# A change to a kernel

A Trainium2 kernel in raw Bass. Each change is traced through the code before it is run; then its result is given, and at the end why.

## The inputs

From the reference program:

~~~python
kernel_name = 'mk_cond_seq_d4_seqx_r2_28f49e'
~~~

The reference program's inputs, by name, type and shape:

~~~text
x: float32 [8, 512, 512]
cond_2048: float32 [8, 1024]
cond_1024: float32 [8, 512]
mask_BxS_ik0: int32 [8, 512]
mask_BxSx1_fk1: float32 [8, 512, 1]
mask_BxS_ff1: float32 [8, 512]
L0_cond_norm_scale: float32 [512]
L0_cond_norm_bias: float32 [512]
L0_cond_Wq: float32 [512, 512]
L0_cond_bq: float32 [512]
L0_cond_Wk: float32 [512, 512]
L0_cond_bk: float32 [512]
L0_cond_Wv: float32 [512, 512]
L0_cond_bv: float32 [512]
L0_cond_film_emb_W: float32 [1024, 1024]
L0_cond_film_emb_b: float32 [1024]
L0_cond_film_norm_scale: float32 [512]
L0_cond_film_norm_bias: float32 [512]
L0_cond_film_out_W: float32 [512, 512]
L0_cond_film_out_b: float32 [512]
L1_cond_ln_w: float32 [512]
L1_cond_ln_b: float32 [512]
L1_cond_Wq: float32 [512, 512]
L1_cond_bq: float32 [512]
L1_cond_Wk: float32 [512, 512]
L1_cond_bk: float32 [512]
L1_cond_Wv: float32 [512, 512]
L1_cond_bv: float32 [512]
L1_cond_W_emb: float32 [1024, 1024]
L1_cond_b_emb: float32 [1024]
L1_cond_ln2_w: float32 [512]
L1_cond_ln2_b: float32 [512]
L1_cond_W_out: float32 [512, 512]
L1_cond_b_out: float32 [512]
L2_cond_norm_w: float32 [512]
L2_cond_norm_b: float32 [512]
L2_cond_q_w: float32 [512, 512]
L2_cond_q_b: float32 [512]
L2_cond_k_w: float32 [512, 512]
L2_cond_k_b: float32 [512]
L2_cond_v_w: float32 [512, 512]
L2_cond_v_b: float32 [512]
L2_cond_emb_w: float32 [1024, 1024]
L2_cond_emb_b: float32 [1024]
L2_cond_sb_norm_w: float32 [512]
L2_cond_sb_norm_b: float32 [512]
L2_cond_out_w: float32 [512, 512]
L2_cond_out_b: float32 [512]
L3_cond_norm1_g: float32 [512]
L3_cond_norm1_b: float32 [512]
L3_cond_norm2_g: float32 [512]
L3_cond_norm2_b: float32 [512]
L3_cond_Wx: float32 [1024, 512]
L3_cond_bx: float32 [1024]
L3_cond_Wz: float32 [1024, 512]
L3_cond_bz: float32 [1024]
L3_cond_Wf: float32 [512, 1024]
L3_cond_bf: float32 [512]
L3_cond_Wada: float32 [1536, 1024]
L3_cond_bada: float32 [1536]
L3_cond_Wc1: float32 [1024, 1024]
L3_cond_bc1: float32 [1024]
L3_cond_Wc2: float32 [1024, 1024]
L3_cond_bc2: float32 [1024]
L3_cond_Wdbc1: float32 [96, 1024]
L3_cond_Wdt1: float32 [1024, 64]
L3_cond_bdt1: float32 [1024]
L3_cond_Alog1: float32 [1024, 16]
L3_cond_Dp1: float32 [1024]
L3_cond_Wdbc2: float32 [96, 1024]
L3_cond_Wdt2: float32 [1024, 64]
L3_cond_bdt2: float32 [1024]
L3_cond_Alog2: float32 [1024, 16]
L3_cond_Dp2: float32 [1024]
~~~

## The kernel

This version passes the check below. Parts that the changes do not touch are left out, as marked.

~~~python
import concourse.bass as bass
from concourse import mybir
from contextlib import ExitStack
F32 = mybir.dt.float32
I32 = mybir.dt.int32
ALU = mybir.AluOpType
ACT = mybir.ActivationFunctionType
AX = mybir.AxisListType
P = 128
B = 8
T = 512
D = 512
# ... lines 13 to 15 left out
TT = T // P
DT = D // P
ET = E // P
EPS = 1e-5
NEG = -1.0e30
SP_CAP = 40.0
NW, NB, BQ, BK, FS, FH, N2W, N2B = range(8)
# ... lines 23 to 26 left out
        for name, n, engine in plan:
            self.first[name] = len(self.by)
            self.by += [engine] * n
        for engine in set(self.by):
            self.per[engine] = self.by.count(engine)
        self.n = len(self.by)
    def full(self, b, name, k=0):
        return (b + 1) * self.n + self.first[name] + k + 1
    def drained(self, b, name, k=0):
        at = self.first[name] + k
        engine = self.by[at]
        return engine, (b + 1) * self.per[engine] + self.by[: at + 1].count(engine)
    def before(self, b, name, k, ring):
        at = self.first[name] + k - ring
# ... lines 41 to 43 left out
        engine = self.by[at + self.n]
        return engine, b * self.per[engine] + self.by[: at + self.n + 1].count(engine)
def absent(stages, eng, semaphore, by, b, first, n=1):
    plan = stages.plan
    at = [i[0] for i in plan].index(first)
    count = lambda part: sum(k for _, k, engine in part if by in ("pe", engine))
    if not count(plan[at:at + n]):
        return
    before = (b + 1) * count(plan) + count(plan[:at])
# ... lines 53 to 55 left out
class LayerSemaphores:
    def __init__(self, nc):
        self.nc, self.held = nc, []
    def take(self, name):
        self.held.append(self.nc.alloc_semaphore(name=name))
        return self.held[-1]
# ... lines 62 to 67 left out
        sb = lambda n, s, t=F32: ctx.enter_context(nc.sbuf_tensor("pro_" + n, s, t))
        sem = lambda n: sems.take("pro_" + n)
        cond = sb("cond", [B, E])
        ident = sb("ident", [P, P])
        silu_t = sb("silu_t", [P, ET, B])
        w_mod = [sb(f"w_mod{i}", [P, ET, 512]) for i in range(2)]
        cols = sb("cols", [P, 3, 8 * DT])
# ... lines 75 to 79 left out
        rows = [sb(f"rows{i}", [B, 512]) for i in range(2)]
# ... lines 81 to 90 left out
        full, drained, mod_step, ada_ready = sem("full"), sem("drained"), sem("mod_step"), sem("ada_ready")
# ... lines 92 to 131 left out
            def _(act):
                act.wait_ge(loaded, 96)
                act.activation(cond[:, :], cond[:, :], ACT.Silu).then_inc(silu_ready, 1)
                for i in range(2 * ET):
                    act.wait_ge(tile_full, i + 1)
                    if i >= 2:
                        act.wait_ge(stored[i % 2], 16 * (i // 2))
                    act.activation(wz_tile[i % 2][:, :], banks[6 + i % 2][:, :], ACT.Copy).then_inc(tile_ready, 1)
# ... lines 140 to 163 left out
                def turn(i):
                    pe.wait_ge(fused_ready, i + 1)
                    if i >= 2:
                        pe.wait_ge(tile_ready, i - 1)
                    for k in range(DT):
                        last = pe.transpose(banks[6 + i % 2][:, k * P:(k + 1) * P],
                                            wz_all[i // ET][:, i % ET, k * P:(k + 1) * P], ident[:, :])
                    last.then_inc(tile_full, 1)
# ... lines 172 to 275 left out
def attention_layer(nc, sems, d, mod_all, banks, layer, x_in, x_out):
    H = (16, 8, 16)[layer]
    dh = D // H
# ... lines 279 to 289 left out
        return banks[(4 if name in ("V", "YT", "K", "Q") else 0) + k]
    pre = f"l{layer}_"
    HG = 4
    NG = H // HG
    UNITS = TT * H
    with ExitStack() as ctx:
        sb = lambda n, s, t=F32: ctx.enter_context(nc.sbuf_tensor(pre + n, s, t))
        sem = lambda n: sems.take(pre + n)
        w = [sb(f"w{i}", [P, DT, D]) for i in range(4)]
        cols = sb("cols", [P, 8 * DT])
        rows = sb("rows", [P, 3, D])
        ident = sb("ident", [P, P])
        block_mask = sb("block_mask", [P, P])
        minus_half = sb("minus_half", [P, TT])
        keep_in = sb("keep_in", [P, B * TT], I32 if layer == 0 else F32)
        keep = sb("keep", [P, B * TT])
        mask_in = [sb(f"mask_in{j}", [P, T], I32 if layer == 0 else F32) for j in range(2)]
        mask_add = sb("mask_add", [P, T])
        x = [sb(f"x{j}", [P, TT, D]) for j in range(2)]
        out = [sb(f"out{j}", [P, TT, D]) for j in range(2)]
        xn = sb("xn", [P, TT, D])
        xn_t = sb("xn_t", [P, DT, T])
        k_t = sb("k_t", [P, DT, T])
        v_tm = sb("v_tm", [P, TT, D])
        q_t = sb("q_t", [P, DT, T])
        stats = sb("stats", [P, TT, 6])
        mv = sb("mv", [P, TT, 2])
        rstd = sb("rstd", [P, TT])
        y_stats = sb("y_stats", [P, TT, 6])
        y_mv = sb("y_mv", [P, TT, 2])
        y_rstd = sb("y_rstd", [P, TT])
# ... lines 321 to 323 left out
        q_sum = sb("q_sum", [P, TT, H])
        if linear:
            k_tm, q_tm, y = (sb(n, [P, TT, D]) for n in ("k_tm", "q_tm", "y"))
            h_t = sb("h_t", [P, DT, T])
            attn = sb("attn", [P, DT, P])
        else:
            prob = sb("prob", [P, 2 * HG, T])
            prob_t = sb("prob_t", [P, 2, HG, TT, T])
            y_t = sb("y_t", [P, DT, T])
            y, h_t = prob[:, 0:TT, :], prob[:, TT:2 * TT, :]
            s_max = sb("s_max", [P, TT * H])
        const_loaded, const_ready, passed = sem("const_loaded"), sem("const_ready"), sem("passed")
        half_ready = sem("half_ready")
        w_ready = [sem(f"w_ready{i}") for i in range(4)]
        x_loaded = [sem(f"x_loaded{j}") for j in range(2)]
        mask_loaded = [sem(f"mask_loaded{j}") for j in range(2)]
        x_stored = [sem(f"x_stored{j}") for j in range(2)]
        psum_full = sem("psum_full")
        drained = {"act": sem("act_drained"), "dve": sem("dve_drained")}
        mask_ready, stats_ready, mv_ready = sem("mask_ready"), sem("stats_ready"), sem("mv_ready")
        var_ready, rstd_ready, xn_ready, xb_ready = sem("var_ready"), sem("rstd_ready"), sem("xn_ready"), sem("xb_ready")
# ... lines 345 to 347 left out
        q_sum_ready, v_ready, out_ready = sem("q_sum_ready"), sem("v_ready"), sem("out_ready")
        y_stats_ready, y_mv_ready, y_var_ready = sem("y_stats_ready"), sem("y_mv_ready"), sem("y_var_ready")
        y_rstd_ready, yn_ready = sem("y_rstd_ready"), sem("yn_ready")
        s_full, s_drained, p_ready = sem("s_full"), sem("s_drained"), sem("p_ready")
        pt_full, pt_ready, pv_done, y_drained = sem("pt_full"), sem("pt_ready"), sem("pv_done"), sem("y_drained")
# ... lines 353 to 366 left out
        def wait_drained(b, name, k):
            engine, count = st.drained(b, name, k)
            return drained[engine], count
# ... lines 370 to 393 left out
            def scores(g):
                quad, t = g // TT, g % TT
                for i in range(HG):
                    if g > 0:
                        pe.wait_ge(s_drained, b * UNITS + g * HG + i - HG + 1)
                    head = slice(dh * i, dh * (i + 1))
                    pe.matmul(banks[i][:, :], q_t[head, quad, t * P:(t + 1) * P], k_t[head, quad, :],
                              start=True, stop=True).then_inc(s_full, 1)
# ... lines 402 to 409 left out
            def values(quad):
                pe.wait_ge(pt_ready, b * UNITS + (quad + 1) * TT * HG)
                if quad >= 2:
                    pe.wait_ge(y_drained, b * DT + quad - 1)
                for m in range(TT):
                    for i in range(HG):
                        h = quad * HG + i
                        last = pe.matmul(banks[6 + quad % 2][dh * i:dh * (i + 1), :], v_tm[:, m, h * dh:(h + 1) * dh],
                                         prob_t[:, quad % 2, i, m, :], start=(m == 0), stop=(m == TT - 1))
                last.then_inc(pv_done, 1)
# ... lines 420 to 433 left out
            def exps(g):
                for i in range(HG):
                    u = g * HG + i
                    act.wait_ge(s_drained, b * UNITS + u + 1)
                    h = (g // TT) * HG + i
                    act.activation(prob[:, u % (2 * HG), :], prob[:, u % (2 * HG), :], ACT.Exp, scale=-1.0,
                                   bias=s_max[:, u:u + 1],
                                   accum_out=q_sum[:, g % TT, h:h + 1]).then_inc(p_ready, 1)
# ... lines 442 to 444 left out
            def scores(g):
                for i in range(HG):
                    u = g * HG + i
                    dve.wait_ge(s_full, b * UNITS + u + 1)
                    if u >= 2 * HG:
                        dve.wait_ge(pt_full, b * UNITS + u - 2 * HG + 1)
                    dve.sem_inc(passed, 1)
                    dve.tensor_tensor_reduce(out=prob[:, u % (2 * HG), :], in0=banks[i][:, :],
                                             in1=mask_add[:, :], op0=ALU.add, op1=ALU.min, scale=-1.0,
                                             scalar=3.0e38, accum_out=s_max[:, u:u + 1]).then_inc(s_drained, 1)
            def y_copy(quad):
                dve.wait_ge(pv_done, b * NG + quad + 1)
                dve.tensor_copy(y_t[:, quad, :], banks[6 + quad % 2][:, :]).then_inc(y_drained, 1)
# ... lines 458 to 481 left out
        with nc.Block() as block:
# ... lines 483 to 492 left out
                def load(b, j):
                    sp.dma_start(x[j][:, :, :], x_in[b].rearrange("(t p) n -> p t n", p=P)).then_inc(x_loaded[j], 16)
                    sp.dma_start(mask_in[j][:, :], d[f"mask{layer}"][b].broadcast_to([P, T])).then_inc(mask_loaded[j], 16)
# ... lines 496 to 523 left out
                def norms(b, pair, j):
                    pool.wait_ge(mv_ready, (b + 1) * TT)
                    pool.sem_inc(passed, 1)
                    pool.tensor_scalar(rstd[:, :], mv[:, :, 1], EPS, 0.0, ALU.add, ALU.add).then_inc(var_ready, 1)
                    pool.wait_ge(var_ready, b + 1)
                    pool.tensor_tensor(rstd[:, :], rstd[:, :], minus_half[:, :], ALU.pow).then_inc(rstd_ready, 1)
                    pool.wait_ge(x_stored[j], pair * 16 + 16)
                    pool.sem_inc(passed, 1)
                    pool.wait_ge(xn_ready, (b + 1) * TT)
                    pool.tensor_tensor(out[j][:, :, :], x[j][:, :, :],
                                       rows[:, 2, :].unsqueeze(1).broadcast_to([P, TT, D]), ALU.add
                                       ).then_inc(xb_ready, 1)
# ... lines 536 to 549 left out
                def drain(b, name, k, out, func, **kw):
                    act.wait_ge(psum_full, st.full(b, name, k))
                    act.activation(out, bank_of(name, k)[:, :], func, **kw).then_inc(drained["act"], 1)
# ... lines 553 to 671 left out
            def _(dve):
# ... lines 673 to 679 left out
                col = lambda v, k: cols[:, v * DT + k:v * DT + k + 1]
                def norm_stats(b, src, out, agg, stats_sem, agg_sem):
                    for t in range(TT):
                        dve.bn_stats(out[:, t, :], src[:, t, :]).then_inc(stats_sem, 1)
                    for t in range(TT):
                        dve.wait_ge(stats_sem, b * TT + t + 1)
                        dve.sem_inc(passed, 1)
                        dve.bn_aggr(agg[:, t, :], out[:, t, :]).then_inc(agg_sem, 1)
                def mask(b, pair, j):
                    dve.wait_ge(mask_loaded[j], pair * 16 + 16)
                    if layer == 0:
                        dve.tensor_scalar(mask_add[:, :], mask_in[j][:, :], 1.0, NEG, ALU.is_equal, ALU.mult
                                          ).then_inc(mask_ready, 1)
                    else:
                        dve.tensor_scalar(mask_add[:, :], mask_in[j][:, :], 1.0, 1.0e6, ALU.subtract, ALU.mult
                                          ).then_inc(mask_ready, 1)
                def norms(b, pair, j):
                    if linear:
                        mask(b, pair, j)
                    dve.wait_ge(x_loaded[j], pair * 16 + 16)
                    norm_stats(b, x[j], stats, mv, stats_ready, mv_ready)
                    dve.wait_ge(rstd_ready, b + 1)
                    if not isinstance(b, int) or b > 0:
                        dve.wait_ge(psum_full, st.full(b - 2, "T", DT - 1))
                    for t in range(TT):
                        dve.tensor_scalar(xn[:, t, :], x[j][:, t, :], mv[:, t, 0:1], rstd[:, t:t + 1],
                                          ALU.subtract, ALU.mult).then_inc(xn_ready, 1)
# ... lines 707 to 710 left out
                        dve.scalar_tensor_tensor(k_t[:, k, :], bank_of("K", k)[:, :], col(BK, k), mask_add[:, :],
                                                 ALU.add, ALU.add).then_inc(drained["dve"], 1)
# ... lines 713 to 720 left out
                        dve.tensor_tensor(q_tm[:, t, :], bank_of("Q", t)[:, :], rows[:, 0, :], ALU.add
                                          ).then_inc(drained["dve"], 1)
# ... lines 723 to 728 left out
                def body(b, pair, j, last):
# ... lines 730 to 743 left out
                        dve.tensor_tensor(v_tm[:, t, :], bank_of("V", t)[:, :], rows[:, 1, :], ALU.add
                                          ).then_inc(drained["dve"], 1)
# ... lines 746 to 748 left out
                    if linear:
# ... lines 750 to 754 left out
                        dve.wait_ge(q_sum_ready, 2 * b + 1)
                        dve.reciprocal(q_sum[:, :, :], q_sum[:, :, :]).then_inc(q_sum_ready, 1)
                        for g in range(DT):
                            dve.wait_ge(psum_full, st.full(b, "A", g))
                            if layer == 0:
                                ins = dve.tensor_tensor(attn[:, g, :], bank_of("A", g)[:, 0:P], block_mask[:, :],
                                                        ALU.mult)
                            else:
                                ins = dve.scalar_tensor_tensor(attn[:, g, :], bank_of("A", g)[:, 0:P],
                                                               k_sum[:, g:g + 1], block_mask[:, :], ALU.mult, ALU.mult)
                            ins.then_inc(drained["dve"], 1)
                        dve.wait_ge(q_sum_ready, 2 * b + 2)
                        for t in range(TT):
                            dve.wait_ge(psum_full, st.full(b, "Y", t))
                            dve.tensor_tensor(y[:, t, :].rearrange("p (h e) -> p h e", e=dh),
                                              bank_of("Y", t)[:, :].rearrange("p (h e) -> p h e", e=dh),
                                              q_sum[:, t, :].unsqueeze(2).broadcast_to([P, H, dh]), ALU.mult
                                              ).then_inc(drained["dve"], 1)
                        dve.wait_ge(*wait_drained(b, "Y", TT - 1))
                    else:
                        dve.wait_ge(mask_ready, b + 2)
                        attention_dve(dve, b)
                    norm_stats(b, y, y_stats, y_mv, y_stats_ready, y_mv_ready)
                    dve.wait_ge(y_rstd_ready, b + 1)
                    for t in range(TT):
                        dve.tensor_scalar(y[:, t, :], y[:, t, :], y_mv[:, t, 0:1], y_rstd[:, t:t + 1],
                                          ALU.subtract, ALU.mult).then_inc(yn_ready, 1)
                    if last:
                        absent(st, dve, drained["dve"], "dve", b, "T", 2)
                        absent(st, dve, drained["dve"], "dve", b, "Q", 1)
                    elif linear:
                        next_k(b)
                        next_q(b)
                    dve.wait_ge(xb_ready, b + 1)
                    for t in range(TT):
                        dve.wait_ge(psum_full, st.full(b, "O", t))
                        dve.tensor_tensor(out[j][:, t, :], bank_of("O", t)[:, :], out[j][:, t, :], ALU.add
                                          ).then_inc(drained["dve"], 1)
                    dve.wait_ge(*wait_drained(b, "O", TT - 1))
                    dve.sem_inc(out_ready, TT)
                first = [i[0] for i in plan].index("T")
                absent(st, dve, drained["dve"], "dve", -1, plan[0][0], first)
                norms(0, 0, 0)
                if linear:
                    next_k(-1)
# ... lines 800 to 805 stand in the diff
        sem = lambda n: sems.take("fr_" + n)
        two = range(2)
        ident = sb("ident", [P, P])
        wx = sb("wx", [P, DT, E])
        w_dbc = sb("w_dbc", [P, 2, DT, 96])
        b_bias = sb("b_bias", [P, 2, 96])
        c_bias = sb("c_bias", [R + N, 2])
        bf_row = sb("bf_row", [P, D])
        minus_half = sb("minus_half", [P, TT])
        x = [sb(f"x{j}", [P, TT, D]) for j in two]
        ada = [sb(f"ada{j}", [P, 3, D]) for j in two]
        xs = [sb(f"xs{j}", [P, TT, D]) for j in two]
        xn = [sb(f"xn{j}", [P, TT, D]) for j in two]
        resid = sb("resid", [P, TT, D])
        xn_t = [sb(f"xn_t{j}", [P, DT, T]) for j in two]
        mx = sb("mx", [P, ET, T])
        dbc = [sb(f"dbc{s}", [R + N, T]) for s in two]
        b_tm = sb("b_tm", [P, TT, 2, N])
        stats = sb("stats", [P, TT, 6])
        mv = sb("mv", [P, TT, 2])
        rstd = sb("rstd", [P, TT])
# ... lines 827 to 829 left out
        cols = mod_all["ssm_cols"]
        const_loaded, half_ready = sem("const_loaded"), sem("half_ready")
        x_loaded, ada_loaded = [sem(f"x_loaded{j}") for j in two], [sem(f"ada_loaded{j}") for j in two]
        stats_ready, mv_ready, var_ready, rstd_ready = sem("stats"), sem("mv"), sem("var"), sem("rstd")
        stats2_ready, mv2_ready, var2_ready, rstd2_ready = sem("stats2"), sem("mv2"), sem("var2"), sem("rstd2")
        norm_ready, scale_ready, xs_ready, xn_ready = sem("norm"), sem("scale"), sem("xs"), sem("xn")
# ... lines 836 to 840 left out
        with nc.Block() as block:
            @block.sync
            def _(sp):
                sp.dma_start(ident[:, :], d["ident"]).then_inc(const_loaded, 16)
                sp.dma_start(b_bias[:, :, :].rearrange("p s n -> p (s n)"), d["dbc_bias_d"].broadcast_to([P, 192])
                             ).then_inc(const_loaded, 16)
                for s in range(2):
                    sp.dma_start(c_bias[:, s:s + 1], d["dbc_bias_d"][:, s * 96:s * 96 + R + N].rearrange("o n -> n o")
                                 ).then_inc(const_loaded, 16)
                sp.dma_start(bf_row[:, :], d["bf_row"].broadcast_to([P, D])).then_inc(const_loaded, 16)
                sp.dma_start(w_dbc[:, :, :, :].rearrange("p s k n -> p (s k n)"), d["wdbc_d"]).then_inc(const_loaded, 16)
                def load(b):
                    sp.dma_start(x[b % 2][:, :, :], x_in[b].rearrange("(t p) n -> p t n", p=P)
                                 ).then_inc(x_loaded[b % 2], 16)
                    sp.dma_start(ada[b % 2][:, :, :].rearrange("p r n -> p (r n)"),
                                 d["ada_d"][b:b + 1, :].broadcast_to([P, 3 * D])).then_inc(ada_loaded[b % 2], 16)
# ... lines 857 to 885 left out
            def _(pool):
# ... lines 887 to 894 left out
                def residual(b):
                    rows = lambda row: row.unsqueeze(1).broadcast_to([P, TT, D])
# ... lines 897 to 912 left out
            def _(act):
                act.wait_ge(const_loaded, 7 * 16)
                for b in range(B):
                    for k in range(DT):
                        act.wait_ge(t_full, b * DT + k + 1)
                        if k == 0 and b >= 2:
                            act.wait_ge(xn_stored, (b - 1) * 16)
                        act.activation(xn_t[b % 2][:, k, :], banks[k % 2], ACT.Identity, scale=cols[:, G2 + k:G2 + k + 1],
                                       bias=cols[:, B2 + k:B2 + k + 1]).then_inc(t_drained, 1)
                    for m in range(ET):
                        act.wait_ge(mx_full, b * ET + m + 1)
                        if m == 0 and b >= 1:
                            act.wait_ge(mx_stored, b * 32)
                        act.activation(mx[:, m, :], banks[6 + m % 2], ACT.Silu, bias=cols[:, BX + m:BX + m + 1]
                                       ).then_inc(mx_ready, 1)
            @block.tensor
            def _(pe):
# ... lines 930 to 965 left out
            def _(dve):
# ... lines 967 to 1018 left out
def scan_layer(nc, sems, d, mod_all, wide, x_out):
# ... lines 1020 to 1026 left out
    with ExitStack() as ctx:
        sb = lambda n, s: ctx.enter_context(nc.sbuf_tensor("sc_" + n, s, F32))
        sem = lambda n: sems.take("sc_" + n)
        two = range(2)
        ident = sb("ident", [P, P])
# ... lines 1032 to 1039 left out
        xn_t = sb("xn_t", [P, DT, T])
# ... lines 1041 to 1058 left out
        cols, bzc = mod_all["ssm_cols"], mod_all["bzc"]
# ... lines 1060 to 1062 left out
        const_loaded, const_ready, cap_ready = sem("const_loaded"), sem("const_ready"), sem("cap_ready")
# ... lines 1064 to 1071 left out
        z_full, z_direct, du_ready, turned, du_t_ready = sem("z_full"), sem("z_direct"), sem("du_ready"), sem("turned"), sem("du_t_ready")
# ... lines 1073 to 1075 left out
        o_full, o_drained, out_ready = sem("o_full"), sem("o_drained"), sem("out_ready")
        with nc.Block() as block:
# ... lines 1078 to 1296 left out
            def _(pe):
# ... lines 1298 to 1324 left out
                def turn(slot):
                    pe.wait_ge(du_ready, slot + 1)
                    for k in range(4):
                        last = pe.transpose(s_bank[:, k * P:(k + 1) * P], du[:, k::4], ident[:, :])
                    last.then_inc(turned, 1)
                def inputs(chunk):
# ... lines 1331 to 1338 left out
                    for k in range(4):
                        for i in range(2):
                            rows = slice(i * 64, (i + 1) * 64)
# ... lines 1342 to 1348 left out
                def sums(quad, h):
# ... lines 1350 to 1354 left out
                    for i in range(2):
                        n = 2 * h + i
                        for g in range(2):
                            to = (g + i) % 2
                            ins = pe.matmul(acc[g][to * 64:(to + 1) * 64, :], half[g * 64:(g + 1) * 64, :],
# ... lines 1360 to 1411 left out
            def _(dve):
# ... lines 1413 to 1449 left out
                def scans(chunk):
                    slot, quad = chunk // 8, chunk // 2
                    s = slot // 8 % 2
                    order = slice(None, None, -1 if s else 1)
# ... lines 1454 to 1457 left out
                    for i in range(2):
                        step = chunk * 2 + i
                        dve.wait_ge(decay_ready, step + 1)
                        dve.tensor_tensor_scan(state[quad % STATES][:, step % 4, order], decay[step % DECAYS][:, order],
                                               pair[:, i, order], 0.0, ALU.mult, ALU.add).then_inc(scanned, 1)
# ... lines 1463 to 1480 left out
def program(nc, d, out):
    with ExitStack() as ctx:
        wide = [ctx.enter_context(nc.psum_tensor(f"wide{i}", [P, 1024], F32)) for i in range(4)]
        banks = [wide[i // 2][:, (i % 2) * 512:(i % 2 + 1) * 512] for i in range(8)]
        sb = lambda n, s: ctx.enter_context(nc.sbuf_tensor(n, s, F32))
        mod_all = {"gain": sb("gain", [P, 3, DT, B]), "shift": sb("shift", [P, 3, DT, B]),
                   "ssm_cols": sb("ssm_cols", [P, 72]), "bzc": sb("bzc", [P, 16])}
        d = dict(d)
        for name, shape in (("wz_tiles", [2 * ET, P, D]), ("wdbc_d", [P, 2 * DT * 96]), ("dbc_bias_d", [1, 192]),
                            ("ada_d", [B, 3 * D]), ("x1", [B, T, D]), ("x2", [B, T, D]), ("x3", [B, T, D]),
                            ("resid_d", [B, T, D]), ("xn_d", [B, P, DT * T]), ("mx_d", [B, ET, P, T]),
                            ("dlt_d", [B, 2, R, T]), ("c_d", [B, 2, N, T]), ("b_d", [B, T, 2 * N])):
            d[name] = nc.dram_tensor(name, shape, F32, kind="Internal").ap()
        cols_loaded = ctx.enter_context(nc.semaphore("cols_loaded"))
        with nc.Block() as block:
            @block.sync
            def _(sp):
                sp.dma_start(mod_all["ssm_cols"][:, :], d["ssm_cols"]).then_inc(cols_loaded, 16)
                sp.wait_ge(cols_loaded, 16)
        sems = LayerSemaphores(nc)
        prologue(nc, sems, d, mod_all, banks)
        sems.clear()
        attention_layer(nc, sems, d, mod_all, banks, 0, d["x"], d["x1"])
# ... lines 1504 to 1510 stand in the diff
        scan_layer(nc, sems, d, mod_all, wide, out)
def kernel(**inputs):
    import numpy as np
    import concourse.bacc as bacc
    from concourse.bass_utils import run_bass_kernel_spmd
    v = {k: np.asarray(a) for k, a in inputs.items()}
    col = lambda a: a.reshape(-1, P).T
    layers = [
        dict(n="L0_cond_", nw="norm_scale", nb="norm_bias", wq="Wq", wk="Wk", wv="Wv", wo="film_out_W", bq="bq",
             bk="bk", bv="bv", bo="film_out_b", mw="film_emb_W", mb="film_emb_b", n2w="film_norm_scale",
             n2b="film_norm_bias"),
        dict(n="L1_cond_", nw="ln_w", nb="ln_b", wq="Wq", wk="Wk", wv="Wv", wo="W_out", bq="bq", bk="bk", bv="bv",
             bo="b_out", mw="W_emb", mb="b_emb", n2w="ln2_w", n2b="ln2_b"),
        dict(n="L2_cond_", nw="norm_w", nb="norm_b", wq="q_w", wk="k_w", wv="v_w", wo="out_w", bq="q_b", bk="k_b",
             bv="v_b", bo="out_b", mw="emb_w", mb="emb_b", n2w="sb_norm_w", n2b="sb_norm_b"),
# ... lines 1526 to 1528 left out
    arrays = {
        "x": v["x"],
        "cond": v["cond_2048"],
        "ident": np.eye(P, dtype=np.float32),
        "block_masks": np.stack([np.kron(np.eye(P // w), np.ones((w, w))) for w in (32, 64)], 1).astype(np.float32),
        "att_w": np.stack([np.stack([g(l, k) for k in ("wq", "wk", "wv", "wo")]) for l in layers]),
        "mod_w": np.stack([g(l, "mw") for l in layers]),
        "att_cols": np.stack([np.concatenate([col(a) for a in (g(l, "nw"), g(l, "nb"), g(l, "bq"), g(l, "bk"),
                                                               g(l, "mb")[:D], g(l, "mb")[D:], g(l, "n2w"),
# ... lines 1538 to 1568 left out
~~~

## The check

Each version is built for the chip and then run in the instruction-level simulator with its race detector on. The run must end, and the outputs must be finite and agree with the reference within bounds. A version can fail by a data race, a semaphore race, a deadlock, NaN or inf, wrong values, a read of memory that it has not written, or a refusal by the build. The simulator fills memory that was never written with NaN and refuses most reads of bytes that still belong to an earlier tile. The race detector takes semaphore waits and drains, with what follows from them, as order. Queue order serves between TensorE's matmuls and transposes, except in the row-tile case below; on another engine it does not order a compute instruction's write after an earlier compute instruction's read, whatever the distance. It also counts as data races, when nothing orders them, two engines on one PSUM bank and 32-partition quadrant, reads included; two matmuls from different row tiles of one tiling mode into one bank and quadrant; and two Pool instructions in which different Q7 cores both read or both write the same 16 partitions, the cores being counted from each operand's start partition. A wait on an engine's compute instruction covers its earlier compute instructions. Most reads of SBUF or PSUM bytes last written under another tensor's name are refused, padding included.

## Change 1, to the kernel above

~~~diff
--- before.py
+++ after.py
@@ -800,6 +800,424 @@
                     next_q(-1)
                 absent(st, dve, drained["dve"], "dve", -1, "O", 1)
                 batches(dve, body)
+def softmax_layer(nc, sems, d, mod_all, banks, x_in, x_out):
+    layer, H = 2, 16
+    dh = D // H
+    HG = 4
+    GROUPS = (H // HG) * TT
+    STEPS = B * GROUPS
+    PT_RING = 2
+    ENGINE = {"YT": "dve", "T": "act", "K": "act", "TY": "act", "Q": "act", "O": "dve", "V": "dve"}
+    s_banks, t_banks, v_bank, f_bank = banks[0:4], banks[4:6], banks[6], banks[7]
+    order = [(name, 0, k) for name in ("T", "K", "Q", "V") for k in range(4)]
+    start, slots = len(order), {}
+    for b in range(B):
+        around = [("YT", b - 1), ("T", b + 1), ("K", b + 1), ("TY", b - 1), ("Q", b + 1), ("O", b - 1), ("V", b + 1)]
+        mine = [(name, c, k) for name, c in around for k in range(4)]
+        for i, part in enumerate(mine):
+            if 0 <= part[1] < B:
+                at = 2 + i * 2 * (GROUPS - 1) // len(mine)
+                slots.setdefault((b * GROUPS + at // 2, at % 2), []).append(part)
+                order.append(part)
+    order += [(name, B - 1, k) for name in ("YT", "TY", "O") for k in range(4)]
+    place = {part: i for i, part in enumerate(order)}
+    def full(name, b, k):
+        return place[name, b, k] + 1
+    def drained_count(at):
+        engine = ENGINE[order[at][0]]
+        return engine, sum(ENGINE[p[0]] == engine for p in order[:at + 1])
+    with ExitStack() as ctx:
+        sb = lambda n, s: ctx.enter_context(nc.sbuf_tensor("l2_" + n, s, F32))
+        sem = lambda n: sems.take("l2_" + n)
+        two = range(2)
+        w = [sb(f"w{i}", [P, DT, D]) for i in range(4)]
+        cols = sb("cols", [P, 8 * DT])
+        rows = sb("rows", [P, 2, D])
+        ident = sb("ident", [P, P])
+        minus_half = sb("minus_half", [P, TT])
+        keep = sb("keep", [P, B * TT])
+        mask_in = sb("mask_in", [P, T])
+        mask_add = [sb(f"mask_add{j}", [P, T]) for j in two]
+        x = sb("x", [P, TT, D])
+        out = [sb(f"out{j}", [P, TT, D]) for j in two]
+        xn = sb("xn", [P, TT, D])
+        xn_t = sb("xn_t", [P, DT, T])
+        k_t = [sb(f"k_t{j}", [P, DT, T]) for j in two]
+        q_t = [sb(f"q_t{j}", [P, DT, T]) for j in two]
+        v_tm = [sb(f"v_tm{j}", [P, TT, D]) for j in two]
+        prob = sb("prob", [P, 2 * HG, T])
+        prob_t = sb("prob_t", [P, PT_RING, HG, TT * P])
+        y_t = sb("y_t", [P, DT, T])
+        y = sb("y", [P, TT, D])
+        h_t = sb("h_t", [P, DT, T])
+        s_max = sb("s_max", [P, 2 * HG])
+        q_sum = [sb(f"q_sum{j}", [P, TT, H]) for j in two]
+        stats = sb("stats", [P, TT, 6])
+        mv = sb("mv", [P, TT, 2])
+        rstd = sb("rstd", [P, TT])
+        y_stats = sb("y_stats", [P, TT, 6])
+        y_mv = sb("y_mv", [P, TT, 2])
+        y_rstd = sb("y_rstd", [P, TT])
+        const_loaded, half_ready = sem("const_loaded"), sem("half_ready")
+        w_ready = [sem(f"w_ready{i}") for i in range(4)]
+        x_loaded, mask_loaded = sem("x_loaded"), sem("mask_loaded")
+        x_stored = [sem(f"x_stored{j}") for j in two]
+        f_full, drained = sem("f_full"), {"act": sem("f_act"), "dve": sem("f_dve")}
+        s_full, s_drained, p_ready, pt_full = sem("s_full"), sem("s_drained"), sem("p_ready"), sem("pt_full")
+        pt_ready = [sem("pt_dve"), sem("pt_act")]
+        pv_done, y_drained = sem("pv_done"), sem("y_drained")
+        mask_ready, stats_ready, mv_ready, var_ready = sem("mask_ready"), sem("stats"), sem("mv"), sem("var")
+        rstd_ready, xn_ready, xb_ready, v_ready = sem("rstd"), sem("xn"), sem("xb"), sem("v_ready")
+        y_stats_ready, y_mv_ready, y_var_ready = sem("y_stats"), sem("y_mv"), sem("y_var")
+        y_rstd_ready, yn_ready, q_sum_ready, out_ready = sem("y_rstd"), sem("yn"), sem("q_sum"), sem("out_ready")
+        def wait_drained(eng, name, b, k):
+            engine, count = drained_count(place[name, b, k])
+            eng.wait_ge(drained[engine], count)
+        with nc.Block() as block:
+            @block.sync
+            def _(sp):
+                sp.dma_start(cols[:, :], d["att_cols"][:, layer, :]).then_inc(const_loaded, 16)
+                sp.dma_start(rows[:, :, :].rearrange("p r n -> p (r n)"),
+                             d["att_rows"][layer:layer + 1, D:3 * D].broadcast_to([P, 2 * D])).then_inc(const_loaded, 16)
+                sp.dma_start(ident[:, :], d["ident"]).then_inc(const_loaded, 16)
+                sp.dma_start(keep[:, :], d["mask2_t"]).then_inc(const_loaded, 16)
+                def load(b):
+                    sp.dma_start(x[:, :, :], x_in[b].rearrange("(t p) n -> p t n", p=P)).then_inc(x_loaded, 16)
+                def load_mask(b):
+                    sp.dma_start(mask_in[:, :], d["mask2"][b].broadcast_to([P, T])).then_inc(mask_loaded, 16)
+                load(0)
+                load_mask(0)
+                for i in (1, 0, 2):
+                    sp.dma_start(w[i][:, :, :], d["att_w"][layer, i].rearrange("(k p) n -> p k n", p=P)
+                                 ).then_inc(w_ready[i], 16)
+                sp.wait_ge(xb_ready, 1)
+                load(1)
+                sp.dma_start(w[3][:, :, :], d["att_w"][layer, 3].rearrange("(k p) n -> p k n", p=P)
+                             ).then_inc(w_ready[3], 16)
+                for b in range(B):
+                    if b + 1 < B:
+                        sp.wait_ge(mask_ready, b + 1)
+                        load_mask(b + 1)
+                    if b >= 1:
+                        sp.wait_ge(out_ready, b * TT)
+                        sp.dma_start(x_out[b - 1].rearrange("(t p) n -> p t n", p=P), out[(b - 1) % 2][:, :, :]
+                                     ).then_inc(x_stored[(b - 1) % 2], 16)
+                    if b + 2 < B:
+                        sp.wait_ge(xb_ready, b + 2)
+                        load(b + 2)
+                sp.wait_ge(out_ready, B * TT)
+                sp.dma_start(x_out[B - 1].rearrange("(t p) n -> p t n", p=P), out[(B - 1) % 2][:, :, :]
+                             ).then_inc(x_stored[(B - 1) % 2], 16)
+                for j in range(2):
+                    sp.wait_ge(x_stored[j], B // 2 * 16)
+            @block.gpsimd
+            def _(pool):
+                pool.memset(minus_half[:, :], -0.5).then_inc(half_ready, 1)
+                pool.wait_ge(half_ready, 1)
+                pool.wait_ge(const_loaded, 4 * 16)
+                def norms(b):
+                    pool.wait_ge(mv_ready, (b + 1) * TT)
+                    pool.tensor_scalar(rstd[:, :], mv[:, :, 1], EPS, 0.0, ALU.add, ALU.add).then_inc(var_ready, 1)
+                    pool.wait_ge(var_ready, b + 1)
+                    pool.tensor_tensor(rstd[:, :], rstd[:, :], minus_half[:, :], ALU.pow).then_inc(rstd_ready, 1)
+                def biased(b):
+                    if b >= 2:
+                        pool.wait_ge(x_stored[b % 2], b // 2 * 16)
+                    pool.wait_ge(xn_ready, (b + 1) * TT)
+                    pool.tensor_tensor(out[b % 2][:, :, :], x[:, :, :],
+                                       rows[:, 1, :].unsqueeze(1).broadcast_to([P, TT, D]), ALU.add
+                                       ).then_inc(xb_ready, 1)
+                def y_norms(b):
+                    pool.wait_ge(y_mv_ready, (b + 1) * TT)
+                    pool.tensor_scalar(y_rstd[:, :], y_mv[:, :, 1], EPS, 0.0, ALU.add, ALU.add).then_inc(y_var_ready, 1)
+                    pool.wait_ge(y_var_ready, b + 1)
+                    pool.tensor_tensor(y_rstd[:, :], y_rstd[:, :], minus_half[:, :], ALU.pow).then_inc(y_rstd_ready, 1)
+                for b in range(B):
+                    norms(b)
+                    if b >= 2:
+                        y_norms(b - 2)
+                    biased(b)
+                y_norms(B - 2)
+                y_norms(B - 1)
+            @block.scalar
+            def _(act):
+                act.wait_ge(const_loaded, 4 * 16)
+                col = lambda v, k: cols[:, v * DT + k:v * DT + k + 1]
+                def drain(name, b, k):
+                    if ENGINE[name] != "act":
+                        return
+                    act.wait_ge(f_full, full(name, b, k))
+                    if name == "T":
+                        ins = act.activation(xn_t[:, k, :], f_bank, ACT.Identity, scale=col(NW, k), bias=col(NB, k))
+                    elif name == "K":
+                        ins = act.activation(k_t[b % 2][:, k, :], f_bank, ACT.Identity, bias=col(BK, k))
+                    elif name == "Q":
+                        ins = act.activation(q_t[b % 2][:, k, :], f_bank, ACT.Identity, bias=col(BQ, k))
+                    else:
+                        ins = act.activation(h_t[:, k, :], f_bank, ACT.Silu, scale=mod_all["gain"][:, layer, k, b:b + 1],
+                                             bias=mod_all["shift"][:, layer, k, b:b + 1])
+                    ins.then_inc(drained["act"], 1)
+                def exps(step, i):
+                    u = step * HG + i
+                    b, g = step // GROUPS, step % GROUPS
+                    h = (g // TT) * HG + i
+                    act.wait_ge(s_drained, u + 1)
+                    act.activation(prob[:, u % (2 * HG), :], prob[:, u % (2 * HG), :], ACT.Exp, scale=-1.0,
+                                   bias=s_max[:, u % (2 * HG):u % (2 * HG) + 1],
+                                   accum_out=q_sum[b % 2][:, g % TT, h:h + 1]).then_inc(p_ready, 1)
+                def turned(step, i):
+                    u = step * HG + i
+                    act.wait_ge(pt_full, u + 1)
+                    if step >= PT_RING:
+                        act.wait_ge(pv_done, step - PT_RING + 1)
+                    act.activation(prob_t[:, step % PT_RING, i, :], t_banks[u % 2], ACT.Copy).then_inc(pt_ready[1], 1)
+                for part in order[:start]:
+                    drain(*part)
+                for i in range(HG):
+                    exps(0, i)
+                for step in range(STEPS):
+                    more = step + 1 < STEPS
+                    if more:
+                        exps(step + 1, 0)
+                        exps(step + 1, 1)
+                    for part in slots.get((step, 0), []):
+                        drain(*part)
+                    turned(step, 2)
+                    if more:
+                        exps(step + 1, 2)
+                    turned(step, 3)
+                    if more:
+                        exps(step + 1, 3)
+                    for part in slots.get((step, 1), []):
+                        drain(*part)
+                for k in range(4):
+                    drain("TY", B - 1, k)
+            @block.tensor
+            def _(pe):
+                pe.wait_ge(const_loaded, 4 * 16)
+                wq, wk, wv, wo = w
+                def filler(name, b, k):
+                    at = place[name, b, k]
+                    if at >= 1:
+                        engine, count = drained_count(at - 1)
+                        pe.wait_ge(drained[engine], count)
+                    if name == "YT":
+                        if k == 0:
+                            pe.wait_ge(y_drained, (b + 1) * DT)
+                        for i in range(4):
+                            last = pe.transpose(f_bank[:, i * P:(i + 1) * P], y_t[:, i, k * P:(k + 1) * P], ident[:, :])
+                    elif name == "T":
+                        if k == 0:
+                            pe.wait_ge(xn_ready, (b + 1) * TT)
+                        for i in range(4):
+                            last = pe.transpose(f_bank[:, i * P:(i + 1) * P], xn[:, i, k * P:(k + 1) * P], ident[:, :])
+                    elif name == "TY":
+                        if k == 0:
+                            pe.wait_ge(yn_ready, (b + 1) * TT)
+                        for i in range(4):
+                            last = pe.transpose(f_bank[:, i * P:(i + 1) * P], y[:, i, k * P:(k + 1) * P], ident[:, :])
+                    elif name in ("K", "Q"):
+                        weight = wk if name == "K" else wq
+                        if b == 0:
+                            pe.wait_ge(w_ready[1 if name == "K" else 0], 16)
+                        for i in range(DT):
+                            last = pe.matmul(f_bank, weight[:, i, k * P:(k + 1) * P], xn_t[:, i, :],
+                                             start=(i == 0), stop=(i == DT - 1))
+                    else:
+                        src, weight = (xn_t, wv) if name == "V" else (h_t, wo)
+                        if b == 0:
+                            pe.wait_ge(w_ready[2 if name == "V" else 3], 16)
+                        for i in range(DT):
+                            last = pe.matmul(f_bank, src[:, i, k * P:(k + 1) * P], weight[:, i, :],
+                                             start=(i == 0), stop=(i == DT - 1))
+                    last.then_inc(f_full, 1)
+                def scores(step):
+                    b, g = step // GROUPS, step % GROUPS
+                    quad, t = g // TT, g % TT
+                    if g == 0:
+                        wait_drained(pe, "K", b, DT - 1)
+                        wait_drained(pe, "Q", b, DT - 1)
+                    for i in range(HG):
+                        if step > 0:
+                            pe.wait_ge(s_drained, (step - 1) * HG + i + 1)
+                        head = slice(dh * i, dh * (i + 1))
+                        pe.matmul(s_banks[i], q_t[b % 2][head, quad, t * P:(t + 1) * P], k_t[b % 2][head, quad, :],
+                                  start=True, stop=True).then_inc(s_full, 1)
+                def turn(step, i):
+                    u = step * HG + i
+                    pe.wait_ge(p_ready, u + 1)
+                    if i >= 2:
+                        pe.wait_ge(pt_ready[0], step * 2 + i - 1)
+                    elif step >= 1:
+                        pe.wait_ge(pt_ready[1], step * 2 - 1 + i)
+                    for m in range(TT):
+                        last = pe.transpose(t_banks[u % 2][:, m * P:(m + 1) * P],
+                                            prob[:, u % (2 * HG), m * P:(m + 1) * P], ident[:, :])
+                    last.then_inc(pt_full, 1)
+                def values(step):
+                    b, g = step // GROUPS, step % GROUPS
+                    quad, t = g // TT, g % TT
+                    if g == 0:
+                        pe.wait_ge(v_ready, (b + 1) * TT)
+                    for j in range(2):
+                        pe.wait_ge(pt_ready[j], 2 * (step + 1))
+                    if t == 0 and step >= TT:
+                        pe.wait_ge(y_drained, step // TT)
+                    for m in range(TT):
+                        for i in range(HG):
+                            h = quad * HG + i
+                            last = pe.matmul(v_bank[dh * i:dh * (i + 1), t * P:(t + 1) * P],
+                                             v_tm[b % 2][:, m, h * dh:(h + 1) * dh],
+                                             prob_t[:, step % PT_RING, i, m * P:(m + 1) * P],
+                                             start=(m == 0), stop=(m == TT - 1))
+                    last.then_inc(pv_done, 1)
+                for part in order[:start]:
+                    filler(*part)
+                scores(0)
+                for step in range(STEPS):
+                    if step + 1 < STEPS:
+                        scores(step + 1)
+                    turn(step, 0)
+                    turn(step, 1)
+                    for part in slots.get((step, 0), []):
+                        filler(*part)
+                    turn(step, 2)
+                    turn(step, 3)
+                    if step >= 1:
+                        values(step - 1)
+                    for part in slots.get((step, 1), []):
+                        filler(*part)
+                values(STEPS - 1)
+                for name in ("YT", "TY", "O"):
+                    for k in range(4):
+                        if name == "O" and k == 0:
+                            wait_drained(pe, "TY", B - 1, DT - 1)
+                        filler(name, B - 1, k)
+            @block.vector
+            def _(dve):
+                dve.wait_ge(const_loaded, 4 * 16)
+                def mask(b):
+                    dve.wait_ge(mask_loaded, (b + 1) * 16)
+                    dve.tensor_scalar(mask_add[b % 2][:, :], mask_in[:, :], 1.0, 1.0e6, ALU.subtract, ALU.mult
+                                      ).then_inc(mask_ready, 1)
+                def norm_stats(b):
+                    dve.wait_ge(x_loaded, (b + 1) * 16)
+                    for t in range(TT):
+                        dve.bn_stats(stats[:, t, :], x[:, t, :]).then_inc(stats_ready, 1)
+                    for t in range(TT):
+                        dve.wait_ge(stats_ready, b * TT + t + 1)
+                        dve.bn_aggr(mv[:, t, :], stats[:, t, :]).then_inc(mv_ready, 1)
+                def normed(b):
+                    dve.wait_ge(rstd_ready, b + 1)
+                    if b >= 1:
+                        dve.wait_ge(f_full, full("T", b - 1, DT - 1))
+                    for t in range(TT):
+                        dve.tensor_scalar(xn[:, t, :], x[:, t, :], mv[:, t, 0:1], rstd[:, t:t + 1],
+                                          ALU.subtract, ALU.mult).then_inc(xn_ready, 1)
+                def y_norm_stats(b):
+                    wait_drained(dve, "YT", b, TT - 1)
+                    for t in range(TT):
+                        dve.bn_stats(y_stats[:, t, :], y[:, t, :]).then_inc(y_stats_ready, 1)
+                    for t in range(TT):
+                        dve.wait_ge(y_stats_ready, b * TT + t + 1)
+                        dve.bn_aggr(y_mv[:, t, :], y_stats[:, t, :]).then_inc(y_mv_ready, 1)
+                def y_normed(b):
+                    dve.wait_ge(y_rstd_ready, b + 1)
+                    for t in range(TT):
+                        dve.tensor_scalar(y[:, t, :], y[:, t, :], y_mv[:, t, 0:1], y_rstd[:, t:t + 1],
+                                          ALU.subtract, ALU.mult).then_inc(yn_ready, 1)
+                def inverse_sums(b):
+                    dve.wait_ge(p_ready, (b + 1) * GROUPS * HG)
+                    dve.reciprocal(q_sum[b % 2][:, :, :], q_sum[b % 2][:, :, :]).then_inc(q_sum_ready, 1)
+                def drain(name, b, k):
+                    if ENGINE[name] != "dve":
+                        return
+                    dve.wait_ge(f_full, full(name, b, k))
+                    if name == "YT":
+                        dve.wait_ge(q_sum_ready, b + 1)
+                        dve.tensor_tensor(y[:, k, :].rearrange("p (h e) -> p h e", e=dh),
+                                          f_bank.rearrange("p (h e) -> p h e", e=dh),
+                                          q_sum[b % 2][:, k, :].unsqueeze(2).broadcast_to([P, H, dh]), ALU.mult
+                                          ).then_inc(drained["dve"], 1)
+                    elif name == "V":
+                        dve.tensor_tensor(v_tm[b % 2][:, k, :], f_bank, rows[:, 0, :], ALU.add
+                                          ).then_inc(drained["dve"], 1)
+                        wait_drained(dve, "V", b, k)
+                        dve.tensor_scalar(v_tm[b % 2][:, k, :], v_tm[b % 2][:, k, :],
+                                          keep[:, b * TT + k:b * TT + k + 1], None, ALU.mult).then_inc(v_ready, 1)
+                    else:
+                        dve.wait_ge(xb_ready, b + 1)
+                        dve.tensor_tensor(out[b % 2][:, k, :], f_bank, out[b % 2][:, k, :], ALU.add
+                                          ).then_inc(drained["dve"], 1)
+                        wait_drained(dve, "O", b, k)
+                        dve.sem_inc(out_ready, 1)
+                def maxima(step, i):
+                    u = step * HG + i
+                    b = step // GROUPS
+                    dve.wait_ge(s_full, u + 1)
+                    if step >= 2:
+                        dve.wait_ge(pt_full, u - 2 * HG + 1)
+                    if step % GROUPS == 0 and i == 0:
+                        dve.wait_ge(mask_ready, b + 1)
+                    dve.tensor_tensor_reduce(out=prob[:, u % (2 * HG), :], in0=s_banks[i], in1=mask_add[b % 2][:, :],
+                                             op0=ALU.add, op1=ALU.min, scale=-1.0, scalar=3.0e38,
+                                             accum_out=s_max[:, u % (2 * HG):u % (2 * HG) + 1]).then_inc(s_drained, 1)
+                def turned(step, i):
+                    u = step * HG + i
+                    dve.wait_ge(pt_full, u + 1)
+                    if step >= PT_RING:
+                        dve.wait_ge(pv_done, step - PT_RING + 1)
+                    dve.tensor_copy(prob_t[:, step % PT_RING, i, :], t_banks[u % 2]).then_inc(pt_ready[0], 1)
+                def y_copy(quad):
+                    dve.wait_ge(pv_done, (quad + 1) * TT)
+                    if quad >= TT:
+                        dve.wait_ge(f_full, full("YT", quad // TT - 1, TT - 1))
+                    dve.tensor_copy(y_t[:, quad % DT, :], v_bank).then_inc(y_drained, 1)
+                mask(0)
+                norm_stats(0)
+                normed(0)
+                for part in order[:start]:
+                    drain(*part)
+                for i in range(HG):
+                    maxima(0, i)
+                for step in range(STEPS):
+                    b, g = step // GROUPS, step % GROUPS
+                    more = step + 1 < STEPS
+                    if g == 0 and b >= 1:
+                        inverse_sums(b - 1)
+                    if more:
+                        maxima(step + 1, 0)
+                        maxima(step + 1, 1)
+                    turned(step, 0)
+                    if more:
+                        maxima(step + 1, 2)
+                    turned(step, 1)
+                    if more:
+                        maxima(step + 1, 3)
+                    for part in slots.get((step, 0), []):
+                        drain(*part)
+                    if g == 0 and b + 1 < B:
+                        norm_stats(b + 1)
+                    if g == 1 and b + 1 < B:
+                        normed(b + 1)
+                    if g == 3 and b >= 1:
+                        y_norm_stats(b - 1)
+                    if g == 5 and b >= 1:
+                        y_normed(b - 1)
+                    if g == 8 and b + 1 < B:
+                        mask(b + 1)
+                    if g % TT == 0 and step >= TT:
+                        y_copy(step // TT - 1)
+                    for part in slots.get((step, 1), []):
+                        drain(*part)
+                y_copy(B * DT - 1)
+                inverse_sums(B - 1)
+                for k in range(4):
+                    drain("YT", B - 1, k)
+                y_norm_stats(B - 1)
+                y_normed(B - 1)
+                for k in range(4):
+                    drain("O", B - 1, k)
 def front_layer(nc, sems, d, mod_all, banks, x_in):
     with ExitStack() as ctx:
         sb = lambda n, s: ctx.enter_context(nc.sbuf_tensor("fr_" + n, s, F32))
@@ -1504,7 +1922,7 @@
         sems.clear()
         attention_layer(nc, sems, d, mod_all, banks, 1, d["x1"], d["x2"])
         sems.clear()
-        attention_layer(nc, sems, d, mod_all, banks, 2, d["x2"], d["x3"])
+        softmax_layer(nc, sems, d, mod_all, banks, d["x2"], d["x3"])
         sems.clear()
         front_layer(nc, sems, d, mod_all, banks, d["x3"])
         sems.clear()
~~~

### Trace

1. Hunk one adds `softmax_layer` and its `order`/`slots` schedule. It adds SBUF tensors `l2_*`, banks 0-3 (scores), 4-5 (turned probabilities), 6 (values) and 7 (filler), with semaphores `f_full`, `drained`, `s_*`, `pt_*`, `pv_done` and others, on SP, Pool, Activation, PE and Vector. Hunk two makes layer 2 call it instead of `attention_layer`.

2. Schedule: 28 parts per batch, `at = 2 + i * 30 // 28`. YT lands at 2..5 (steps 1-2), T at 6..9 (steps 3-4), K at 10..13 (steps 5-6). TY is at 14, 15, 17, 18 (steps 7-9), Q at 19..22 (9-11), O at 23..26 (11-13), V at 27..30 (13-15). The largest `at // 2` is 15, so no slot leaves its batch. `at` rises with `i`, and each engine visits (step,0) before (step,1), so all visit parts in `order`. `place + 1` and `drained_count` then match the increments. The tail YT, TY, O for batch 7 follows O(6) in both places.

3. Space: weights 32768, rows 4096, ident 512, masks 6144, x 8192, out 16384, xn and xn_t 16384, k_t, q_t and v_tm 49152, prob 16384, prob_t 16384, y_t, y and h_t 24576, small ones about 1.1 KB. That is about 192 KB decimal, under about 208 KiB with roughly 20 KB spare. About 36 semaphores are held. Tensor and semaphore share names such as `l2_stats`; `front_layer` does likewise with `fr_stats`, so the namespaces are separate.

4. Bank 7: can PE overwrite it before it is drained? Each `filler` waits for `drained_count(at - 1)`. With T(1,0) as example, the prior part in batch 0 is V(0,3), on Vector. Its first instruction carries `drained["dve"]` and is the one that reads the bank; the later keep multiply reads only `v_tm`. One reader at a time follows.

5. Banks 4 and 5: u even uses bank 4. `turn(step, 2)` waits `pt_ready[0] >= 2*step+1`, which is Vector's copy of i=0. `turn(step+1, 0)` waits `pt_ready[1] >= 2*step+1`, Activation's copy of i=2. For i=3 and i=1 the counts are 2*step+2 and 2*step. At step 5: 11, 12, then 11, 12 on the other semaphore at step 6. Each is exact.

6. Bank 6: `values` writes columns t*P of each quadrant with `start=(m == 0)`. The Trainium skill's PSUM page says such a start clears bits over the whole bank in that quadrant, not data. Groups for the four i sit in different quadrants, and earlier t groups are complete, so no sum is lost. `y_copy(quad)` waits `pv_done >= 4(quad+1)`, and the next quad's t=0 waits `y_drained, step // TT`. At step 4 that is 1, from y_copy(0). No overlap.

7. Banks 0-3: row tile i writes only bank i, so no two row tiles meet in a bank. Rewriting waits `s_drained, (step-1)*HG+i+1`, the same head one step back.

8. `prob` and `s_max`, eight slots: `maxima` at step 2, i=0 has u=8 and waits `pt_full >= 1`. That transpose waited on `p_ready`, hence after the exponential had read both `prob` and `s_max`. `prob_t` has two slots; step 2 waits `pv_done >= 1`, values(0). Good on both writers.

9. Could the step loop deadlock? PE step s: scores(s+1) needs maxima(s), issued in Vector's step s-1. turn(s,0) and turn(s,1) need exps from step s-1 and copies of s-1. Fillers need earlier drains. turn(s,2) needs Vector's turned(s,0), issued before any step-s drain. values(s-1) needs copies of s-1. Vector's y_copy at s=4 needs values(3), in PE's step 4 after turn(4,3), which needs turned(4,1), already issued before y_copy. values(4), in PE step 5, needs y_copy(0). No circle. At the end, y_copy(31) awaits values(127), which PE issues after its loop.

10. Batch-level circle: `biased(b+1)` waits for the store of b-1, after O(b-1) at step 13 of batch b. What waits on biased(b+1)? Among others load(b+2), needed at batch b+1 step 0, and norms(b+2). O(b-1) itself needs only `xb_ready >= b`. SP's iteration b issues load_mask(b+1) before waiting for out(b-1), so mask(b+1) at step 8 is served. SP entered that iteration after biased(b), whose store dependency ended in batch b-1. On Pool, y_norms(b-1) comes before biased(b+1), so y_normed at step 5 is not held by the store. Batch 0: load(1) after `xb_ready >= 1`, and norms(1) then follows. Batch 7: y_norms(6) and y_norms(7) stand after the loop. It advances.

11. Write-after-read on Vector, where queue order does not count. mask(b+1) rewrites the copy read by maxima of b-1. Those reads precede `s_drained`, then `p_ready`, then a `pt_full` that Vector has since waited on. bn_aggr rewrites `mv` read by normed(b): `x_loaded` follows `xb_ready`, which follows `xn_ready`. `stats` is covered by `mv_ready` then `rstd_ready`. `y_mv`, `y_stats` and `y` are covered by `yn_ready`, then TY, then a later `f_full` wait. y_normed in place follows bn_stats through `y_stats_ready` and `y_rstd_ready`.

12. Cross-engine buffers: `xn` waits `full("T", b-1, 3)`. `xn_t`, `k_t`, `q_t`, `h_t` and `v_tm` are rewritten after an `f_full` from a PE instruction later than their last readers; for v_tm, values(16b-1) runs at step 16b, V(b+1) at step 13. `y_t` waits for YT of the previous batch. `q_sum[b%2]` is rewritten at exps(16b), after an `s_drained` later than YT(b-2). `x` waits on `xb_ready`, `out` on `x_stored`. The reciprocal waits 64(b+1) `p_ready` and YT waits `q_sum_ready`.

13. First reads and values: every `q_sum[t,h]` is written by 64 exponentials before the reciprocal. PE waits for K, Q, V drains before use; each weight has its own semaphore. YT puts feature quad*128+32i+e in token order, matching `v_tm` slices h*dh. `rows` D:3D gives the value and output biases, consistent with old rows 1 and 2.

14. The name `mask2_t` and the old Q drain are in left-out lines; they cannot be checked. For masked keys the exponential is zero already, so `keep` changes little.

15. Semaphore counting: each compute semaphore has one incrementing engine, x and mask loads are one in flight, and const_loaded is waited on at its total of 64. `out_ready` is raised after its own wait on the drain.

16. Weighing: no printed line fails. The riskiest new access is the single `y` and bank 6 reuse across steps, closed by `pe.wait_ge(y_drained, step // TT)` and the later `f_full` waits. The remaining doubt lies in unprinted host data, so a pass is the forecast.

Verdict before the run: it passes the check (chance of passing: 87 in 100).

### Result

The version passed the check. It also gave the right result on a Trainium2 chip.

## Why change 1 passed

A near version deadlocked:

~~~text
DeadlockException: Deadlock detected!
simulate(): machine quiescent with 17 timeline(s) still parked — deadlock:
  Core 0: DVE waits for PE, PE waits for DVE.
  The program has branches, so an instruction said to be still to come may never run.
  Core 0: DVE is stuck at I-16047 (EventSemaphore, just before kernel.py:1137): l2_f_full (Sem111) is 32 and must be >= 33. PE I-9035 (Matmult, kernel.py:1007) would add 1, but comes 3 instructions after I-9032, where PE is stuck; 191 more instructions would add to it.
  Core 0: PE is stuck at I-9032 (Matmult, kernel.py:1007)
~~~

From that version to this one:

~~~diff
--- before.py
+++ after.py
@@ -817,5 +817,5 @@
         for i, part in enumerate(mine):
             if 0 <= part[1] < B:
-                at = i * 2 * GROUPS // len(mine)
+                at = 2 + i * 2 * (GROUPS - 1) // len(mine)
                 slots.setdefault((b * GROUPS + at // 2, at % 2), []).append(part)
                 order.append(part)
@@ -921,4 +921,5 @@
                     pool.wait_ge(var_ready, b + 1)
                     pool.tensor_tensor(rstd[:, :], rstd[:, :], minus_half[:, :], ALU.pow).then_inc(rstd_ready, 1)
+                def biased(b):
                     if b >= 2:
                         pool.wait_ge(x_stored[b % 2], b // 2 * 16)
@@ -932,9 +933,9 @@
                     pool.wait_ge(y_var_ready, b + 1)
                     pool.tensor_tensor(y_rstd[:, :], y_rstd[:, :], minus_half[:, :], ALU.pow).then_inc(y_rstd_ready, 1)
-                norms(0)
-                for b in range(1, B):
+                for b in range(B):
+                    norms(b)
                     if b >= 2:
                         y_norms(b - 2)
-                    norms(b)
+                    biased(b)
                 y_norms(B - 2)
                 y_norms(B - 1)
~~~

The easiest break was the first filler of a new batch. `filler("YT", b, 0)` waits for `y_drained` at `(b + 1) * DT`. The last of those four increments comes from `y_copy(step // TT - 1)`, which Vector reaches at `g == 0` of the next batch, after the `(step, 0)` slot.

The near version used `at = i * 2 * GROUPS // len(mine)`, so YT(0,0) sat in slot (16, 0). There Vector's `drain` waits for `f_full` at 33 ahead of y_copy(3). PE's transpose needs `y_drained` at 4 and stands ahead of values(15), which y_copy(3) also needs.

The message fits: 16 opening parts plus 16 in batch 0 make 32. The missing 33rd is YT(0,0)'s fourth transpose, 3 instructions after the first, where PE is stuck. Of 224 parts, 191 follow it. That PE waits there on `y_drained` is likely; the message does not name it.

`at = 2 + ...` moves YT to steps 1 and 2, after values(15) and y_copy(3).

The Pool hunks remove another circle (not run alone). Formerly y_norms(0) preceded norms(2), yet Vector needs rstd(2) at `g == 1` and gives `y_mv` at `g == 3`. The new order is `norms(b)`, `y_norms(b - 2)`, `biased(b)`, which also keeps `y_norms` ahead of the store wait. These rules come from the code and the message.

The trace in hindsight. The forecast was right. Step 2 gave the deciding fact, YT in steps 1-2, and step 10 traced most of the Pool ordering. Step 9 declared "No circle" with "Fillers need earlier drains". That is incomplete: YT(b,0) also needs `y_drained` at 4(b+1), so y_copy(4b+3), which was not compared with the slot. Nor did step 10 compare norms(b) with y_norms(b-2).

Step 13 is false in "every `q_sum[t,h]` is written by 64 exponentials": one exponential writes each entry, 64 in all per batch.

Step 14 rested on left-out host lines and a guess about `keep`. The passing result settles that doubt for the check's inputs, and the correct chip run supports it there.

To carry over. When filler work is spread over slots of a software pipeline, take the first filler of a batch and check that what it waits for is issued before its slot on every engine that stops for that filler, including the helper engine's order of norms and stores.
